# A change to a kernel

A Trainium2 kernel in Tile. Each change is traced through the code before it is run; then its result is given, and at the end why.

## The inputs

From the reference program:

~~~python
kernel_name = 'mk_pixart_seq_d1_seqx_r4_5fe24f'
~~~

The reference program's inputs, by name, type and shape:

~~~text
x: float32 [16, 256, 256]
cond_1024: float32 [16, 256]
ctx_1024: float32 [16, 256, 256]
L0_xcond_W_mod: float32 [256, 1536]
L0_xcond_b_mod: float32 [1536]
L0_xcond_W_qkv: float32 [256, 768]
L0_xcond_b_qkv: float32 [768]
L0_xcond_W_proj: float32 [256, 256]
L0_xcond_b_proj: float32 [256]
L0_xcond_W_qc: float32 [256, 256]
L0_xcond_b_qc: float32 [256]
L0_xcond_W_kvc: float32 [256, 512]
L0_xcond_b_kvc: float32 [512]
L0_xcond_W_cproj: float32 [256, 256]
L0_xcond_b_cproj: float32 [256]
L0_xcond_W_mlp1: float32 [256, 1024]
L0_xcond_b_mlp1: float32 [1024]
L0_xcond_W_mlp2: float32 [1024, 256]
L0_xcond_b_mlp2: float32 [256]
~~~

## The kernel

This version passes the check below. Parts that the changes do not touch are left out, as marked.

~~~python
from collections import defaultdict
from itertools import chain
from contextlib import ExitStack
import concourse.bass as bass
import concourse.tile as tile
from concourse import mybir
from concourse.masks import make_identity
from concourse._compat import with_exitstack
F32 = mybir.dt.float32
F32R = mybir.dt.float32r
AF = mybir.ActivationFunctionType
ALU = mybir.AluOpType
AX = mybir.AxisListType
P = 128
EPS = 1e-6
@with_exitstack
def pixart_block(
    ctx: ExitStack,
    tc: tile.TileContext,
    x, cond, ctxt,
    W_mod, b_mod, W_qkv, W_proj, b_proj, W_qc, W_kvc,
    W_cproj, b_cproj, W_mlp1, W_mlp2, b_mlp2, bias_rows,
    out,
):
    nc = tc.nc
    B, N, H = x.shape
    NH = 16
    HD = H // NH
    SCALE = HD ** -0.5
    NT = N // P
    KC = H // P
    MLP = W_mlp1.shape[1]
    NF = MLP // P
    class InOrder:
        def __init__(self, eng, on):
            self.eng, self.on = eng, on
        def __getattr__(self, op):
            f = getattr(self.eng, op)
            def issue(*a, **k):
                i = f(*a, **k)
                return tc.keep_in_program_order(i) if self.on else i
            return issue
    E_ = {'CUT': 8, 'LN': {'s': 'pool', 'c': 'pool', 'q': 'pool'}, 'ON': (1, 1, 1), 'L0': -16, 'L1': 1, 'S0': -7, 'A0': 0, 'T0': 1, 'S1': 5, 'A1': 7, 'L2': 9, 'T1': 9, 'S2': 32, 'AP': 23, 'DV': (0, 1), 'HP': (1, 0), 'BZ': {}, 'AV': {1: [(1, 2), (1, 3)], 9: [(0, 0), (0, 1)]}, 'AHEAD': (0, 0, 0, 0, 0, 2), 'TW': {(21, 6): 'cb', (23, 5): 'u0', (23, 7): 'u1', (25, 2): 'u2', (27, 3): 'u3', (27, 7): 'h2a', (28, 0): 'l2 h0p u5', (28, 2): 'h1p', (28, 4): 'h3p', (28, 7): 'u4 u6', (29, 0): 'l3d', (29, 1): 'l0', (29, 2): 'l1', (29, 7): 'h5p', (30, 1): 'u7 h6d h7p', (30, 3): 'h4p', (31, 1): 'l4 l6d', (31, 2): 'l5d x2', (31, 4): 'l7', (31, 7): 'b2'}, 'BE': 'G0 av P g0 A1 G1 G2 N1 F7 g1 S0 PF s2 G3 aT aL p2 a2 G4 x3 b3 S1 S2 T2 C r0 G5 S3 G6 S4 s3 CF x4 F8 g2 G7 S5 F9 p3 S6 G8 a3 r1 G9 F10 G10 T3 g3 b4 S7 s4 F11 S8 S9 F12 G11 p4 a4 F13 r2 S10 G12 x5', 'XP': 1, 'IL': 1, 'MF': 0, 'SH': 4, 'RAMP': 1, 'HA': 1, 'MP': 16, 'W': (7, 1, 0, 0), 'PRE': 'load z0kp silu b12 turn brow L0a z0qp L0b b4 L0d T0t hik scale lok sc1 lg L1a b5 T0h L1b T0l ld2 one0 shift b3 K0a bk hiq lc L1d lp L2a K0m loq K0h T1t K0y0p T1h K0l K0x0 bq hiv K0l0 T1l z1qp K0x1 K0l1 Q0a Q0m K1a K0y1p lov Q0h Q0l Q0x1 K1b Q0l0 bv z1kp V0a Q0l1 Q0x0 Q1a Q1b L2b Q1y0 K1x0 V0b K1l b9 Q0y0p Q0y1p Q1l', 'SL': {(-1, 0): 'L2c ld3 K1l0 K1y1', (-1, 1): 'Q1l0 T2t Q1y1 V1a T2h Q1x0 K1l1 K1x1 T2p', (-1, 2): 'wm V1b Q1x1 z2kp vone', (-1, 3): 'ga K1y0', (-1, 4): 'pb M0 Q1l1 ld4 gs L3a', (-1, 5): 'L3b L3p one1', (-1, 6): 'one2 K2a L3c K2m', (-1, 7): 'z2qp mods cb', (0, 0): 'gm lx sp0', (0, 2): 'sp1 sc2', (0, 3): 'sp3', (0, 6): 'sp2', (1, 4): 'sp4'}}
    PE = InOrder(nc.tensor, True)
    ACT, DVE, POOL, SP = (InOrder(e, True) for e in (nc.scalar, nc.vector, nc.gpsimd, nc.sync))
    const = ctx.enter_context(tc.tile_pool(name="const", bufs=1))
    work = ctx.enter_context(tc.tile_pool(name="work", bufs=2))
    dram = ctx.enter_context(tc.tile_pool(name="dram", bufs=2, space=bass.MemoryType.DRAM))
    psum = ctx.enter_context(tc.tile_pool(name="psum", bufs=2, space=bass.MemoryType.PSUM))
    LONG, SHORT = "gen", "tr"
    ps_turn = [0]
    def ps_gen(name, tag=None):
        if tag is None and ps_turn[0] is not None:
            ps_turn[0] ^= 1
            tag = (SHORT, LONG)[ps_turn[0]]
        tag = tag or SHORT
        return psum.tile([P, 512], F32, tag=tag, name=name, bufs=2)
    wz = const.tile([P, P], F32, name="wz")
    DVE.memset(wz, 0.0)
    ident = const.tile([P, P], F32, name="ident")
    make_identity(nc, ident)
    mhalf = const.tile([P, 2], F32, name="mhalf")
    POOL.memset(mhalf, -0.5)
    big = [const.tile([P, 2, 8, N], F32R, name=f"big{i}") for i in range(3)]
    vts = [const.tile([P, NT, NH, 32], F32, name=f"v{i}") for i in range(3)]
    mxs = [const.tile([P, 160], F32, name=f"mx{i}") for i in range(3)]
    for t_ in mxs:
        POOL.memset(t_, 0.0)
    wself = const.tile([P, 16, H], F32R, name="wself")
    ones = const.tile([8, N], F32, name="ones")
    DVE.memset(ones, 1.0)
    BMOD, BQKV, BQC, BKVC, BM1 = 0, 12, 18, 20, 24
    ct_ = work.tile([B, 2, H], F32, tag="qkh", name="c_sb", bufs=3)
    c_sb, th = ct_[:, 0], ct_[:, 1]
    SP.dma_start(c_sb, cond)
    X = {}
    def tok(ap, b):
        return ap[b].rearrange("(t p) h -> p t h", p=P)
    def load_x(b):
        X[b] = work.tile([P, NT, H], F32, tag="x", name=f"x_{b}", bufs=5)
        SP.dma_start(X[b], tok(x, b))
    brow = const.tile([32, P], F32, name="brow")
    def stage(w_ap, c0, name, tag="pt", bufs=5, t=None, q=SP):
        if t is None:
            t = work.tile([P, KC, H], F32, tag=tag, name=name, bufs=bufs)
        q.dma_start(t, w_ap[:, c0:c0 + H].rearrange("(k p) c -> p k c", p=P))
        return t
    def split(hi, lo, src, eng=POOL, hp=0):
        (DVE, POOL, ACT)[E_['HP'][hp]].tensor_copy(hi, src) if E_['HP'][hp] < 2 else ACT.copy(hi, src)
        eng.tensor_tensor(lo, src, hi, ALU.subtract)
    def wtile(name, c):
        return [const.tile([P, KC, c], F32R, name=f"{name}{s}") for s in ("h", "l")]
# ... lines 93 to 95 left out
    cpT = const.tile([P, 12, B], F32, name="cpT")
    bqkv = const.tile([P, 6, B], F32, name="bqkv")
    sc1 = const.tile([P, 2, 2, B], F32, name="sc1")
    bT = const.tile([P, 32], F32, name="bT")
    sT = const.tile([P, KC, B], F32, name="sT")
    cb = const.tile([P, H], F32, name="cb")
    gd = dram.tile([B, 4, H], F32, name="gd", bufs=1)
    cd = dram.tile([1, H], F32, name="cd", bufs=1)
    st = psum.tile([P, 2, 512], F32, tag="st", name="st", bufs=1)
    sp = [psum.tile([P, 512], F32, tag=f"s{r}", name=f"s{r}", bufs=1) for r in range(2)]
    spots = []
    def cols(dst, src, rhs, bias, name, pst=None):
        if pst is None:
            pst = st[:, len(spots) % 2, 2 * B * len(spots):]
# ... lines 110 to 119 left out
    def busy(n, where):
        for _ in range(n):
            PE.matmul(where[:, :P], wz, wz, start=True, stop=True)
    ts = [work.tile([P, 2, KC, H], F32, tag="pt", name=f"wf{i}", bufs=5) for i in range(3)]
    wm0, wm1, wk, wq, wv = (ts[i // 2][:, i % 2] for i in range(5))
    dummy = const.tile([P, 2], F32, name="dummy")
    def f_load():
        X[0] = work.tile([P, NT, H], F32, tag="x", name="x_0", bufs=5)
        ACT.dma_start(X[0], tok(x, 0))
        stage(W_mod, H, "", t=wm1)
        SP.dma_start(brow, bias_rows)
        stage(W_qkv, H, "", t=wk)
        stage(W_mod, 0, "", t=wm0)
        stage(W_qkv, 0, "", t=wq)
        load_x(1)
        stage(W_qkv, 2 * H, "", t=wv)
    def f_silu():
        ACT.activation(dummy, mhalf, AF.Tanh)
        ACT.activation(th, c_sb, AF.Tanh, scale=0.5)
        DVE.scalar_tensor_tensor(th, th, 1.0, c_sb, ALU.add, ALU.mult)
    def f_turn():
        pst = st[:, 1, 480:]
        for k in range(KC):
            PE.transpose(pst[:, k * B:(k + 1) * B], th[:, k * P:(k + 1) * P], ident[:B, :B])
        ACT.mul(sT.rearrange("p k b -> p (k b)"), pst[:, :KC * B], 0.5)
    def f_brow():
        pst = sp[1][:, :32]
        PE.transpose(pst[:, :32], brow, ident[:32, :32])
        ACT.copy(bT, pst[:, :32])
    def f_scale():
        cols(cpT[:, 2:4], [wm1], sT, bT[:, BMOD + 2:BMOD + 4], "scale")
    def f_sc1():
        DVE.tensor_scalar(sc1[:, 0], cpT[:, 2:4], 1.0, None, ALU.add)
    def f_shift():
        cols(cpT[:, 0:2], [wm0], sT, bT[:, BMOD:BMOD + 2], "shift")
    def f_b(i):
        w = (wq, wk, wv)[i]
        cols(bqkv[:, 2 * i:2 * i + 2], [w], cpT, bT[:, BQKV + 2 * i:BQKV + 2 * i + 2], "b" + "qkv"[i])
    def f_hi(i):
        ACT.copy((Wq, Wk, Wv)[i][0], (wq, wk, wv)[i])
    def f_lo(i):
        w = (Wq, Wk, Wv)[i]
        (POOL if i < 2 else DVE).tensor_tensor(w[1], (wq, wk, wv)[i], w[0], ALU.subtract)
    gA = []
    def f_loads_g():
        gb = work.tile([B, 2, 2, H], F32, tag="pt", name="gb", bufs=5)
        gA.extend([gb[:, 0], gb[:, 1], stage(W_mod, 2 * H, "wga", "g", 3)])
        SP.dma_start(gA[1][:, 0], b_mod[2 * H:3 * H].partition_broadcast(B))
    def f_loads_p():
        gA.append(stage(W_proj, 0, "wp_f", "g", 3))
        SP.dma_start(gA[1][:, 1], b_proj.partition_broadcast(B))
    cB = []
    def f_loads_c():
        cB.extend([const.tile([1, H], F32, name="bc"), stage(W_cproj, 0, "wcp_f", "x1", 7)])
        SP.dma_start(cB[0], b_cproj.partition_broadcast(1))
    def f_ga():
        pst = ps_gen("ps_ga")
        for k in range(KC):
            PE.matmul(pst[:B, :H], sT[:, k], gA[2][:, k], start=(k == 0), stop=(k == KC - 1))
        DVE.tensor_tensor(gA[0][:, 0], pst[:B, :H], gA[1][:, 0], ALU.add)
    def f_pb():
        pst = ps_gen("ps_pb")
        for k in range(KC):
            PE.matmul(pst[:B, :H], bqkv[:, 4 + k], gA[3][:, k], start=(k == 0), stop=(k == KC - 1))
        DVE.tensor_tensor(gA[0][:, 1], pst[:B, :H], gA[1][:, 1], ALU.add)
    def f_gs():
        POOL.tensor_tensor(gA[0][:, 1], gA[0][:, 1], gA[0][:, 0], ALU.mult)
        SP.dma_start(gd[:, 0:2], gA[0])
    def f_cb():
        pst = ps_gen("ps_cb")
        for k in range(KC):
            PE.matmul(pst[:1, :H], bT[:, BKVC + 2 + k:BKVC + 3 + k], cB[1][:, k],
                      start=(k == 0), stop=(k == KC - 1))
        DVE.tensor_tensor(cB[0], pst[:1, :H], cB[0], ALU.add)
        SP.dma_start(cd, cB[0])
    def f_loads_x():
        cB.extend([stage(W_kvc, 0, "wkc_f", "g", 3), stage(W_qc, 0, "wqc_f", "c", 2),
                   stage(W_kvc, H, "wvc_f", "x1", 7)])
    def f_split(i):
        w = (Wp, Wkc, Wqc, Wvc, Wcp)[i]
        split(w[0], w[1], (gA, cB, cB, cB, cB)[i][(3, 2, 3, 4, 1)[i]])
    wm = []
    def f_wm():
        wm.extend(stage(W_mod, c * H, f"wmod{c}", "x1", 7) for c in (3, 4))
        gm.append(stage(W_mod, 5 * H, "wmod5", "x1", 7))
        gm.append(work.tile([B, 2, H], F32, tag="x1", name="gB", bufs=7))
        SP.dma_start(gm[1][:, 0], b_mod[5 * H:6 * H].partition_broadcast(B))
        SP.dma_start(gm[1][:, 1], b_mlp2.partition_broadcast(B))
    gm = []
    def f_gm():
        w, gB = gm
        pst = ps_gen("ps_gm")
        for k in range(KC):
            PE.matmul(pst[:B, :H], sT[:, k], w[:, k], start=(k == 0), stop=(k == KC - 1))
        DVE.tensor_tensor(gB[:, 0], pst[:B, :H], gB[:, 0], ALU.add)
        POOL.tensor_tensor(gB[:, 1], gB[:, 1], gB[:, 0], ALU.mult)
        SP.dma_start(gd[:, 2:4], gB)
    def f_mods():
        cols(cpT[:, 6:10], wm, sT, bT[:, BMOD + 6:BMOD + 10], "mods", ps_gen("ps_mods"))
    def f_sc2():
        DVE.tensor_scalar(sc1[:, 1], cpT[:, 8:10], 1.0, None, ALU.add)
    class Box:
        pass
    def layernorm(src, name):
        o = Box()
        def stats():
            o.st = work.tile([P, NT, 6], F32, tag="bnst", name=f"st_{name}")
            for t in range(NT):
                DVE.bn_stats(o.st[:, t], src()[:, t])
        def rstd(power=True):
            o.mv = work.tile([P, NT, 2], F32, tag="bnmv", name=f"mv_{name}")
            for t in range(NT):
                DVE.bn_aggr(o.mv[:, t], o.st[:, t])
            o.rs = work.tile([P, NT], F32, tag="rstd", name=f"rs_{name}")
            if power:
                o.pow()
        def pow():
            POOL.tensor_scalar(o.rs, o.mv[:, :, 1], EPS, None, ALU.add)
            POOL.tensor_tensor(o.rs, o.rs, mhalf, ALU.pow)
        def apply(eng=E_['LN'].get(name[0])):
            o.xn = work.tile([P, NT, H], F32, tag="xn", name=f"xn_{name}", bufs=3)
            for t in range(NT):
                if eng == "act":
                    ACT.activation(o.xn[:, t], src()[:, t], AF.Identity, bias=o.nb[:, t:t + 1],
                                   scale=o.rs[:, t:t + 1])
                else:
                    (DVE if eng == "dve" else POOL).tensor_scalar(
                        o.xn[:, t], src()[:, t], o.mv[:, t, 0:1], o.rs[:, t:t + 1],
                        ALU.subtract, ALU.mult)
        def shift():
            o.nb = work.tile([P, NT], F32, tag="nb", name=f"nb_{name}")
            POOL.tensor_scalar(o.nb, o.mv[:, :, 0], -1.0, None, ALU.mult)
            POOL.tensor_tensor(o.nb, o.nb, o.rs, ALU.mult)
        o.steps, o.pow, o.shift = [stats, rstd, apply], pow, shift
        return o
    def whole(pieces, o):
        for i, p in enumerate(pieces):
            PE.transpose(o.ps[:, i * P:(i + 1) * P], p, ident)
    HALF = 0.53
    def after(name):
        gate = PE.nop()
        tc.add_manual_dep(gate.ins, name, mybir.DependencyInfo(
            mybir.DependencyClass.Sync, mybir.DependencyReason.DATA), reason="one bank, two halves of the array")
    def half_turns(pieces, o):
        done = []
        def half(h):
            rows = slice(64 * h, 64 * h + 64)
            for i, p in enumerate(pieces):
                if i == 0 and done:
                    after(done[0])
                ins = PE.transpose(o.ps[:, i * P + 64 * h:i * P + 64 * h + 64], p[rows], ident[rows, rows])
                if i == len(pieces) - 1:
                    done.append(ins.ins.name)
                yield HALF
        return half(0), half(1)
    def transposed(src, name, scale=None, pool=False, bias=None):
        o = Box()
        def pieces():
            o.ps = ps_gen(f"psT_{name}", SHORT)
            return [src()[:, t, f * P:(f + 1) * P] for f in range(KC) for t in range(NT)]
        def turn():
            whole(pieces(), o)
        def halves():
            return half_turns(pieces(), o)
        def evac():
            y = o.y = work.tile([P, KC, N], F32, tag="y", name=f"y_{name}", bufs=2)
            if scale is None:
                ACT.copy(y.rearrange("p k n -> p (k n)"), o.ps)
            else:
                for f in range(KC):
                    ACT.activation(y[:, f], o.ps[:, f * N:(f + 1) * N], AF.Identity, scale=scale[f],
                                   bias=bias[f] if bias else 0.0)
        def cut():
            hi = work.tile([P, KC, N], F32R, tag="xTh", name=f"xTh_{name}", bufs=5)
            lo = work.tile([P, KC, N], F32R, tag="xTl", name=f"xTl_{name}", bufs=5)
            o.xT = (hi, lo)
            POOL.tensor_copy(hi, o.y)
            POOL.tensor_tensor(lo, o.y, hi, ALU.subtract)
        def high():
            hi = work.tile([P, KC, N], F32R, tag="xTh", name=f"xTh_{name}", bufs=5)
            lo = work.tile([P, KC, N], F32R, tag="xTl", name=f"xTl_{name}", bufs=5)
            o.xT = (hi, lo)
            if scale is None:
                ACT.copy(hi.rearrange("p k n -> p (k n)"), o.ps)
            else:
                for f in range(KC):
                    ACT.activation(hi[:, f], o.ps[:, f * N:(f + 1) * N], AF.Identity, scale=scale[f])
        def low():
            hi, lo = o.xT
            if scale is None:
                DVE.tensor_tensor(lo.rearrange("p k n -> p (k n)"), o.ps,
                                  hi.rearrange("p k n -> p (k n)"), ALU.subtract)
            else:
                for f in range(KC):
                    DVE.scalar_tensor_tensor(lo[:, f], o.ps[:, f * N:(f + 1) * N], scale[f],
                                             hi[:, f], ALU.mult, ALU.subtract)
        def low_pool():
            hi, lo = o.xT
            y = work.tile([P, KC, N], F32, tag="y", name=f"y_{name}", bufs=2)
            if scale is None:
                ACT.copy(y.rearrange("p k n -> p (k n)"), o.ps)
            else:
                for f in range(KC):
                    ACT.activation(y[:, f], o.ps[:, f * N:(f + 1) * N], AF.Identity, scale=scale[f])
            POOL.tensor_tensor(lo, y, hi, ALU.subtract)
        o.parts = [turn, high, low]
        o.low_pool, o.low_dve = low_pool, low
        o.turn, o.high, o.low = turn, high, low_pool if pool else low
        o.halves, o.evac, o.cut = halves, evac, cut
        return o
    def mm3(dst, W, f, xT):
        n = 0
        for k in range(KC):
            for a, b in ((W[0], xT[0]), (W[0], xT[1]), (W[1], xT[0])):
                PE.matmul(dst, a[:, k, f * P:(f + 1) * P], b[:, k],
                          start=(n == 0), stop=(n == 3 * KC - 1))
                n += 1
    def mm3_tok(dst, xT, t, W, kn=KC, start=True, stop=True):
        n = 0
        for k in range(kn):
            for a, b in ((xT[0], W[0]), (xT[0], W[1]), (xT[1], W[0])):
                PE.matmul(dst, a[:, k, t * P:(t + 1) * P], b[:, k],
                          start=(start and n == 0), stop=(stop and n == 3 * kn - 1))
                n += 1
    def lane(o, half):
        rows = slice(half * 64, half * 64 + 64)
        if half:
# ... lines 347 to 363 left out
    def lane0(x):
        if x:
            x.ps, x.fresh = ps_gen(f"ps_{x.name}", LONG), True
        return lane(x, 0) if x else iter(())
    def lane1(y):
        return lane(y, 1) if y else iter(())
    def take(it, n):
        for _ in range(n):
            yield next(it, 1)
    def beside(a, b):
        ab, at = [chain(*a), chain(*b)], [0, 0]
        while min(at) < 1e9:
            i = at[1] < at[0]
            at[i] += next(ab[i], 1e9)
    def to_stack(W, src, bias, dst, which, name):
        o = Box()
        lo_row = (2, 1)[which]
        o.W, o.src, o.tok, o.name = W, src, False, name
        def first():
            o.ps = ps_gen(f"ps_{name}", LONG)
            mm3(o.ps[:, 0:N], W, 0, src.xT)
        def third():
            mm3(o.ps[:, N:], W, 1, src.xT)
        def second():
            third()
            high()
        def high():
            o.hi = work.tile([P, KC, N], F32R, tag="qkh", name=f"h_{name}", bufs=3)
            for f in range(KC):
                ACT.activation(o.hi[:, f], o.ps[:, f * N:(f + 1) * N], AF.Identity, bias=bias[f])
        def low():
            o.lo = work.tile([P, KC, N], F32R, tag="qkl", name=f"l_{name}", bufs=3)
            for f in range(KC):
                DVE.scalar_tensor_tensor(o.lo[:, f], o.ps[:, f * N:(f + 1) * N], bias[f], o.hi[:, f],
                                         ALU.add, ALU.subtract)
        def low_pool():
            o.lo = work.tile([P, KC, N], F32R, tag="qkl", name=f"l_{name}", bufs=3)
            y = work.tile([P, KC, N], F32, tag="A", name=f"y_{name}", bufs=1)
            for f in range(KC):
                ACT.activation(y[:, f], o.ps[:, f * N:(f + 1) * N], AF.Identity, bias=bias[f])
            POOL.tensor_tensor(o.lo, y, o.hi, ALU.subtract)
        def send(f, part, q=SP):
            row = f * 64 + ((0, 3 - lo_row)[part] if part < 2 else lo_row)
            q.dma_start(dst[row:row + 4 * HD - 3:4].bitcast(F32), (o.hi if part < 2 else o.lo)[:, f].bitcast(F32))
        def send_all():
            for part in range(3):
                for f in range(KC):
                    send(f, part)
# ... lines 412 to 419 left out
        return o
    def to_v(W, src, vt, name):
        o = Box()
        o.W, o.src, o.tok, o.name = W, src, True, f"v_{name}"
        def first():
            o.ps = ps_gen(f"psv_{name}", SHORT)
            mm3_tok(o.ps[:, 0:H], src.xT, 0, W)
        def second():
            mm3_tok(o.ps[:, H:], src.xT, 1, W)
            keep()
        def keep():
            ACT.copy(vt[:, :, :, 0:HD], o.ps.rearrange("p (t h i) -> p t h i", t=NT, h=NH))
# ... lines 432 to 435 left out
    G = {}
    X2d = dram.tile([B, N, H], F32, name="x2d", bufs=1)
    def load(u):
        if u.kind == "s":
            load_x(u.b)
        elif u.kind == "m":
            mlp_load(u.b)
        else:
            u.ct = work.tile([P, NT, H], F32, tag="c", name=f"c_{u.b}")
            SP.dma_start(u.ct, tok(ctxt, u.b))
    def bc_t(ap):
        return ap.unsqueeze(1).to_broadcast([P, NT, H])
    def build_pre(u):
        b = u.b
        u.mx = mxs[u.n % 3]
        if u.kind == "s":
            ln = layernorm(lambda: X[b], f"s{b}")
            u.ln = [ln]
            T = transposed(lambda: ln.xn, f"s{b}", [sc1[:, 0, f, b:b + 1] for f in range(KC)])
# ... lines 455 to 458 left out
        else:
            lc = layernorm(lambda: u.ct, f"c{b}")
            lx = layernorm(lambda: X1[b], f"q{b}")
            u.ln = [lc, lx]
            Tc = transposed(lambda: lc.xn, f"c{b}", pool=True)
            Tx = transposed(lambda: lx.xn, f"q{b}", pool=True)
            u.T = [Tc, Tx]
            u.K = to_stack(Wkc, Tc, [bT[:, BKVC + f:BKVC + f + 1] for f in range(KC)], u.k, 1, f"kc{b}")
            u.Q = to_stack(Wqc, Tx, [bT[:, BQC + f:BQC + f + 1] for f in range(KC)], u.q, 0, f"qc{b}")
            u.V = to_v(Wvc, Tc, u.v, f"c{b}")
    def build_post(u):
        b, name = u.b, f"{u.kind}{u.b}"
        W = Wp if u.kind == "s" else Wcp
        o = Box()
        def begin():
            if u.kind == "c":
                return
            G[b] = work.tile([P, 2, H], F32, tag="g", name=f"g_{b}", bufs=3)
            SP.dma_start(G[b].rearrange("p a h -> p (a h)"),
                         gd[b, 0:2].rearrange("a h -> (a h)").partition_broadcast(P))
        def gate():
            if u.kind == "c":
                return
            o.xg = work.tile([P, NT, H], F32, tag="x1", name=f"xg_{b}", bufs=7)
            POOL.tensor_tensor(o.xg, X[b], bc_t(G[b][:, 1]), ALU.add)
        def pieces(hf):
            o.ps = ps_gen(f"psA{hf}_{name}", SHORT)
            return [u.oT[hf][:, r, t * P:(t + 1) * P] for t in range(NT) for r in range(2)]
        def turn(hf):
            whole(pieces(hf), o)
        def halves(hf):
            return half_turns(pieces(hf), o)
        def norm(hf):
            if hf == 0:
                o.A = work.tile([P, NT, H], F32, tag="A", name=f"A_{name}", bufs=1)
            pv = o.ps.rearrange("p (x h c) -> p x h c", x=4, h=4)
            rc = work.tile([P, 4, 4, 1], F32, tag="rc", name=f"rc{hf}_{name}")
            DVE.reciprocal(rc, pv[:, :, :, HD:HD + 1])
            A = o.A.rearrange("p t (r f) -> p (t r) f", r=2)[:, :, 64 * hf:64 * hf + 64]
            DVE.tensor_tensor(A.rearrange("p x (h i) -> p x h i", h=4),
                              pv[:, :, :, 0:HD], rc.to_broadcast([P, 4, 4, HD]), ALU.mult)
        aT = transposed(lambda: o.A, f"a{name}", pool=True)
        def proj(half):
            if half == 0:
                o.ps = ps_gen(f"psP_{name}")
            for t in range(NT):
                for k in range(KC):
                    for a, b in (((1, 0),) if half else ((0, 0), (0, 1))):
                        PE.matmul(o.ps[:, t * H:(t + 1) * H], aT.xT[a][:, k, t * P:(t + 1) * P], W[b][:, k],
                                  start=(half == t == k == b == 0), stop=(half == 1 and t == NT - 1 and k == KC - 1),
                                  skip_group_check=True)
        def end():
            t1 = work.tile([P, NT, H], F32, tag="t1", name=f"t1_{name}")
            o.t1 = t1
            ACT.copy(t1.rearrange("p t h -> p (t h)"), o.ps)
        def add():
            t1 = o.t1
            if u.kind == "s":
                POOL.tensor_tensor(t1, t1, bc_t(G[b][:, 0]), ALU.mult)
                X1[b] = o.xg
                POOL.tensor_tensor(X1[b], o.xg, t1, ALU.add)
            else:
                POOL.tensor_tensor(t1, t1, X1[b], ALU.add)
                o.out = t1
        def store():
            if u.kind == "c":
                SP.dma_start(tok(X2d, b), o.out)
        def finish():
            o.out = work.tile([P, NT, H], F32, tag="t1", name=f"t1_{name}")
            DVE.tensor_tensor(o.out.rearrange("p t h -> p (t h)"), o.ps,
                              X1[b].rearrange("p t h -> p (t h)"), ALU.add)
            store()
        o.finish = finish
        o.W, o.src, o.tok, o.name = W, aT, True, f"P_{name}"
        o.aT, o.begin, o.gate, o.turn, o.norm, o.proj, o.end, o.add, o.store = aT, begin, gate, turn, norm, proj, end, add, store
        u.post, o.halves, o.n = o, halves, u.n
    def heads(g):
        return [(par, 2 * g + j) for j in range(2) for par in range(2)]
    turn_of_s = [0]
    def side(home, r):
        return home[r] if isinstance(home, (list, tuple)) else home[:, r]
    def s_tile(u, g, par, t, bank=None, home=sp):
        alone = bank is None
        if alone:
# ... lines 543 to 545 left out
        for j in range(2):
            PE.matmul(side(home, bank)[:, j * N:(j + 1) * N],
                      u.q[par * 64:par * 64 + 63, 2 * g + j, t * P:(t + 1) * P],
                      u.k[par * 64:par * 64 + 63, 2 * g + j, :], start=True, stop=True)
            if j == 0:
                yield 1
        mx = u.mx[:, 128 * (g // 2):128 * (g // 2) + 16].rearrange("p (r a t) -> p r a t", r=2, a=4)
        a = slice(2 * (g % 2), 2 * (g % 2) + 2)
        if alone or apart:
            DVE.tensor_reduce(mx[:, par, a, t], side(home, bank).rearrange("p (j n) -> p j n", j=2),
                              AX.X, ALU.max)
        elif bank == 1:
            DVE.tensor_reduce(mx[:, :, a, t], home.rearrange("p r (j n) -> p r j n", j=2),
                              AX.X, ALU.max)
        yield 1
    def m_part(u, hf):
        u.pm = ps_gen(f"psm_{u.n}_{hf}", SHORT)
        PE.transpose(u.pm[:, :P], u.mx[:, 32 * hf:32 * hf + P], ident)
        m_send(u, hf)
    def m_halves(u, hf):
        o = Box()
        o.ps = u.pm = ps_gen(f"psm_{u.n}_{hf}", SHORT)
        return half_turns([u.mx[:, 32 * hf:32 * hf + P]], o)
    def m_send(u, hf):
        m = work.tile([P, P], F32R, tag="m", name=f"m_{u.n}_{hf}", bufs=1)
        at = 96 * hf
        ACT.mul(m[at:at + 16], u.pm[at:at + 16, :P], -1.0)
        SP.dma_start(u.q[63:128:64, 4 * hf:4 * hf + 4, :].bitcast(F32), m[at:at + 16].bitcast(F32))
    def t_part(u, pair, par, st):
        for c in range(NT):
            PE.matmul(side(st, par)[:, c * N:(c + 1) * N],
                      u.k[par * 64:par * 64 + 64, pair, c * P:(c + 1) * P],
                      u.q[par * 64:par * 64 + 64, pair, :], start=True, stop=True)
            if c == 0:
                yield 1
        yield 1
    def exp(u, pair, st):
        u.pt[pair] = work.tile([P, 2, NT, N], F32, tag="pt", name=f"pt_{u.n}_{pair}", bufs=5)
        if isinstance(st, list):
            for r in range(2):
                ACT.activation(u.pt[pair][:, r].rearrange("p c n -> p (c n)"), st[r], AF.Exp, scale=SCALE)
            return
        ACT.activation(u.pt[pair].rearrange("p r c n -> p (r c n)"), st.rearrange("p r n -> p (r n)"),
                       AF.Exp, scale=SCALE)
    later = []
    def exps():
        for f in later:
            f()
        later.clear()
    def in_turn(*pieces):
        for _ in range(2):
            for f in pieces:
                next(f)
    def av_part(u, g):
        if g % 2 == 0:
            u.po = ps_gen(f"o_{u.n}_{g}", SHORT).rearrange("p (g n) -> p g n", g=2)
        for c in range(NT):
            for h in range(4):
                par, pair = g % 2, g // 2 * 4 + h
                PE.matmul(u.po[h * 32:(h + 1) * 32, g % 2], u.v[:, c, par * 8 + pair], u.pt[pair][:, par, c],
                          start=(c == 0), stop=(c == NT - 1), tile_position=(0, h * 32))
        if g % 2 == 1:
            oT = work.tile([P, 2, N], F32, tag="oT", name=f"oT_{u.n}_{g}")
            last = u.n == nu - 1 and g == 3
            (DVE.tensor_copy if last else ACT.copy)(oT.rearrange("p g n -> p (g n)"),
                                                    u.po.rearrange("p g n -> p (g n)"))
            u.oT.append(oT)
    seq = [("s", b) for b in range(5)]
    for b in range(B):
        if b + 5 < B:
            seq.append(("s", b + 5))
        seq.append(("c", b))
    units = []
    for n, (kind, b) in enumerate(seq):
        u = Box()
        u.n, u.kind, u.b = n, kind, b
        u.qk, u.v = big[n % 3], vts[n % 3]
        u.q, u.k = u.qk[:, 0], u.qk[:, 1]
        u.oT, u.pt = [], {}
        units.append(u)
    nu = len(units)
    M = {}
    def mlp_load(b):
        m = M[b] = M.get(b) or Box()
        if not hasattr(m, "h"):
            m.h, m.hT, m.kept = {}, {}, []
        m.xt = work.tile([P, NT, H], F32, tag="x" if b > 1 else "c", name=f"x2_{b}", bufs=5 if b > 1 else 2)
        SP.dma_start(m.xt, tok(X2d, b))
        m.ln = layernorm(lambda: m.xt, f"m{b}")
    def mlp_bias(b):
        POOL.tensor_tensor(M[b].xt, M[b].xt, bc_t(cb), ALU.add)
    def mlp_stats(b, power=False):
        M[b].ln.steps[0]()
        M[b].ln.steps[1](power)
    def mlp_apply(b):
        M[b].ln.steps[2]("dve")
    def mlp_gates(b):
        m = M[b]
        m.g = work.tile([P, 2, H], F32, tag="g", name=f"gm_{b}", bufs=3)
        SP.dma_start(m.g.rearrange("p a h -> p (a h)"),
                     gd[b, 2:4].rearrange("a h -> (a h)").partition_broadcast(P))
    def mlp_residual(b):
        m = M[b]
        m.xg = work.tile([P, NT, H], F32, tag="x1", name=f"xmg_{b}", bufs=7)
        DVE.tensor_tensor(m.xg, m.xt, bc_t(m.g[:, 1]), ALU.add)
    def mlp_T(b):
        m = M[b]
        pst = ps_gen(f"psT_m{b}", SHORT)
        for f in range(KC):
            for t in range(NT):
                PE.transpose(pst[:, f * N + t * P:f * N + (t + 1) * P],
                             m.ln.xn[:, t, f * P:(f + 1) * P], ident)
        y = work.tile([P, KC, N], F32, tag="y", name=f"xTf_m{b}", bufs=2)
        hi, lo = (Wkc, Wqc)[b % 2]
        for f in range(KC):
            DVE.tensor_scalar(y[:, f], pst[:, f * N:(f + 1) * N], sc1[:, 1, f, b:b + 1],
                              cpT[:, 6 + f, b:b + 1], ALU.mult, ALU.add)
        if b in E_['DV']:
            DVE.tensor_copy(hi, y)
# ... lines 665 to 670 left out
    TURN = 6
    def mlp_turn(b):
        m = M[b]
        m.z = work.tile([P, 4, KC, NT * 32], F32, tag="xn", name=f"z_{b}", bufs=3)
        m.y = work.tile([P, 4, KC, NT * 32], F32, tag="y", name=f"yT_{b}", bufs=2)
        for t in range(NT):
            DVE.transpose(m.z[:, :, :, 32 * t:32 * t + 32].rearrange("p j k c -> p k j c"),
                          m.ln.xn[:, t].rearrange("p (k c j) -> p k j c", k=KC, j=4))
        for a in range(4):
            SP.dma_start(m.y[:, a].rearrange("p k c -> p (k c)"),
                         m.z[32 * a:32 * a + 32].rearrange("r j k c -> r j (k c)"))
    def mlp_turned(b):
        m = M[b]
        hi, lo = m.xT = (Wkc, Wqc)[b % 2]
        for f in range(KC):
            DVE.tensor_scalar(m.z[:, :, f], m.y[:, :, f], sc1[:, 1, f, b:b + 1],
                              cpT[:, 6 + f, b:b + 1], ALU.mult, ALU.add)
        y = m.z.rearrange("p a k c -> p k a c")
        hi, lo = [w.rearrange("p k (a c) -> p k a c", a=4) for w in (hi, lo)]
        DVE.tensor_copy(hi, y)
        DVE.tensor_tensor(lo, y, hi, ALU.subtract)
    NCH = NF // 2
    def mlp_first(b, c):
        ph = ps_gen(f"ph_{b}_{c}", LONG).rearrange("p (j n) -> p j n", j=2)
        for j in range(2):
            mm3(ph[:, j], W1, 2 * c + j, M[b].xT)
        M[b].h[c] = ph
    def to_hidden(b, c, src, park):
        o = Box()
        o.W, o.src, o.tok, o.name = [w[:, :, c * 2 * P:(c + 1) * 2 * P] for w in W1], src, False, f"h_{b}_{c}"
        def keep():
            kept = park() if callable(park) else park
            for j in range(2):
                f = BM1 + 2 * c + j
                ACT.activation(kept[:, j], o.ps[:, j * N:(j + 1) * N], AF.Identity, bias=bT[:, f:f + 1])
            M[b].h[c] = kept
            M[b].kept.append(c)
# ... lines 708 to 710 left out
    def ahead_of_mlp(n, b):
        u = Box()
        u.n, u.kind, u.b = n, "m", b
        m = M[b] = M.get(b) or Box()
        if not hasattr(m, "h"):
            m.h, m.hT, m.kept = {}, {}, []
        return u
    def mlp_gelu(b, c):
# ... lines 719 to 722 left out
        hf, hh, hl = [work.tile([P, 2, N], t, tag=tag, name=f"{n}_{b}_{c}", bufs=bufs)
# ... lines 724 to 737 left out
    def mlp_second(b, c):
# ... lines 739 to 742 left out
        done = c == NCH - 1
        if done:
            t1 = work.tile([P, NT, H], F32, tag="t1", name=f"mt_{b}")
            y = work.tile([P, NT, H], F32, tag="x1", name=f"y_{b}", bufs=7)
# ... lines 747 to 764 left out
    def tail_word(w):
# ... lines 766 to 772 left out
        if c == "u":
            if j < 4:
                wf[j] = stage(W_mlp1, j * H, f"w1_{j}", "x")
            else:
                wf[j] = work.tile([P, 2, H], F32, tag="x", name=f"w2_{j}", bufs=5)
# ... lines 778 to 787 left out
    at = defaultdict(list)
    u0, u1 = units[:2]
    def one_rows(i):
        for par in range(2):
            SP.dma_start(big[i][par * 64 + 63:par * 64 + 64, 1].bitcast(F32), ones)
# ... lines 793 to 839 left out
    for i in range(5):
        word[f"sp{i}"] = lambda i=i: f_split(i)
    word["vone"] = lambda: [POOL.memset(v[:, :, :, HD:], 1.0) for v in vts]
    for n, f in (("load", f_load), ("silu", f_silu), ("turn", f_turn), ("brow", f_brow),
                 ("scale", f_scale), ("sc1", f_sc1), ("shift", f_shift),
                 ("lg", f_loads_g), ("lp", f_loads_p), ("lc", f_loads_c), ("lx", f_loads_x),
                 ("ga", f_ga), ("pb", f_pb), ("gs", f_gs), ("cb", f_cb),
                 ("wm", f_wm), ("mods", f_mods), ("sc2", f_sc2), ("gm", f_gm)):
        word[n] = f
    for i in range(3):
        for n, f in (("b", f_b), ("hi", f_hi), ("lo", f_lo)):
            word[n + "qkv"[i]] = lambda f=f, i=i: f(i)
    for w in E_['PRE'].split():
        word[w]()
    for p, ws in E_['SL'].items():
        at[p] += [word[w] for w in ws.split()]
    ACT.on, POOL.on, SP.on = E_['ON']
    tail = []
    for i in range(3):
        b = i if i < 2 else 0
        u = ahead_of_mlp(nu + i, b)
        u.T, u.ln = [], []
        if i < 2:
            u.ln = [layernorm(lambda b=b: M[b].xt, f"m{b}")]
            u.T = [transposed(lambda u=u: u.ln[0].xn, f"m{b}", [sc1[:, 1, f, b:b + 1] for f in range(KC)],
                              bias=[cpT[:, 6 + f, b:b + 1] for f in range(KC)])]
            M[b].src = u.T[0]
        places = (("g", 3), ("g", 3), ("x1", 7)), (("x1", 7), 0, 1), (None,)
        def park(i, c):
            tag = places[i][c]
            if isinstance(tag, tuple):
                return lambda: work.tile([P, 2, N], F32, tag=tag[0], name=f"hk_{i}_{c}", bufs=tag[1])
            return tag if tag is None else vts[2].rearrange("p t (a h) i -> p t a (h i)", a=2)[:, tag]
        u.K = to_hidden(b, 0 if i < 2 else 3, M[b].src, park(i, 0))
        if i < 2:
            u.Q, u.V = to_hidden(b, 1, M[b].src, park(i, 1)), to_hidden(b, 2, M[b].src, park(i, 2))
        tail.append(u)
    def unit(n):
        return units[n] if 0 <= n < nu else None
    def later_unit(n):
        return tail[n - nu] if nu <= n < nu + len(tail) else unit(n)
    def visit(n, k, home=sp):
        v, e = unit(n + 1), k
        s = t = none
        if v:
            s = [s_tile(v, e // 2, par, e % 2, par, home) for par in range(2)]
        if n >= 0:
            bank = sp if n == nu - 1 and k % 2 else st
            t = [t_part(units[n], k, par, bank) for par in range(2)]
            later.append(lambda: exp(units[n], k, bank))
        return s, t
    none = (), ()
    PLAN = [
        ("kh", "s t m1", "m1 t s", "m1s kH E o1 add gate kl"),
        ("c1", "s t Q12", "t P2 s P10", "L1 ld kL E"),
        ("", "s t T pe A1 V3", "s t Q4 T A1 Q1", "hadd E L2 Te Tc c2"),
        ("", "s t V9", "Q1 t s Q6", "E n1"),
        ("qh store", "s t", "s t qH", "E L3 o0 ql qL"),
        ("", "t s a E m0 K6", "t s V4 a m0 V2", "ae ac m0s e5 lc s1"),
        ("", "s t K1 A0 K5 U E", "V2 t s V4 U A0", "begin e6 Vk Ue s6"),
        ("", "s t P12", "K2 t s K1 K9", "E n0 Uc s7 e7"),
    ]
    lanes = {}
    def beat(n, k):
        if n < 0:
            s, t = visit(n, k, (st, sp)[k % 2])
            beside([s[0]], [s[1]])
            return
        cur, prev, nxt = unit(n), unit(n - 1), unit(n + 1)
        q2, q3, q4 = (v if v and v.n >= m else None
                      for v, m in zip(map(later_unit, (n + 2, n + 3, n + 4)), (1, 2, 3)))
        p1, p2, p3 = (v and v.post for v in map(unit, (n - 1, n - 2, n - 3)))
        whole_p = prev and prev.n == nu - 2
        if p2 and p2.n > nu - 3:
            p2 = None
        if p3 and p3.n > nu - 4:
            p3 = None
        lc = q4 if q4 and q4.kind == "c" else None
        ls = q4 if q4 and q4.kind in ("s", "m") and q4.ln else None
        lx = q3 if q3 and q3.kind == "c" else None
        late = lx and lx.b in (0, B - 2, B - 1)
        early = lc if lc and lc.b not in (0, B - 2, B - 1) else None
        c5 = unit(n + 5)
        ln = lambda v, i: lambda *a: v.ln[i].steps
        def attention(v, hf):
            if v:
                av_part(v, 2 * hf)
                av_part(v, 2 * hf + 1)
        on = lambda v, f: f if v else lambda: None
        T1 = lx and (lx.T[1],)
        do = {
            "E": exps, "o1": lambda: attention(prev, 1), "o0": lambda: attention(cur, 0),
            "kh": on(q2, lambda: q2.K.high()), "kl": on(q2, lambda: q2.K.low()),
            "kH": on(q2, lambda: q2.K.send_high()), "kL": on(q2, lambda: q2.K.send_low()),
            "qh": on(q2 and hasattr(q2, "Q"), lambda: q2.Q.high()), "ql": on(q2 and hasattr(q2, "Q"), lambda: q2.Q.low()),
            "qH": on(q2 and hasattr(q2, "Q"), lambda: q2.Q.send_high()), "qL": on(q2 and hasattr(q2, "Q"), lambda: q2.Q.send_low()),
            "Vk": on(q2 and hasattr(q2, "V"), lambda: q2.V.keep()),
            "m1s": lambda: m_send(cur, 1), "m0s": on(nxt, lambda: m_send(nxt, 0)),
            "Te": on(q3 and q3.T, lambda: q3.T[0].evac()), "Tc": on(q3 and q3.T, lambda: q3.T[0].cut()),
            "Ue": on(lx, lambda: lx.T[1].evac()), "Uc": on(lx, lambda: lx.T[1].cut()),
            "ae": on(p1, lambda: p1.aT.evac()), "ac": on(p1, lambda: p1.aT.cut()),
            "n1": on(p1, lambda: p1.norm(1)), "n0": lambda: cur.post.norm(0),
            "pe": on(p2, lambda: p2.end()), "hadd": on(p2 and (p2.n == nu - 3), lambda: (p2.add(), p2.store())),
            "add": on(p3, lambda: p3.add()), "gate": on(p1, lambda: p1.gate()),
            "store": on(p3, lambda: p3.store()), "begin": lambda: cur.post.begin(),
            "ld": on(ls and n > 0, lambda: load(ls)),
            "lc": on(c5 and c5.kind == "c", lambda: load(c5)),
            "c1": on(lc, lambda: lc.ln[0].steps[0]()),
            "c2": on(lc or ls and ls.kind == "m", lambda: [f() for f in lc.ln[0].steps[1:]] if lc else mlp_bias(ls.b)),
            "s1": on(ls, lambda: ls.ln[0].steps[0]()),
            "s6": on(ls, lambda: ls.ln[0].steps[1]()),
            "s7": on(ls, lambda: ls.ln[0].steps[2]()),
            "e5": on(early, lambda: early.ln[1].steps[0]()),
            "e6": on(early, lambda: early.ln[1].steps[1]()),
            "e7": on(early, lambda: early.ln[1].steps[2]()),
            "L1": on(late, lambda: lx.ln[1].steps[0]()), "L2": on(late, lambda: (lx.ln[1].steps[1](), lx.ln[1].shift())),
            "L3": on(late, lambda: lx.ln[1].steps[2]("act")),
        }
        turn = {
            "m1": lambda: m_halves(cur, 1), "m0": on(nxt, lambda: m_halves(nxt, 0)),
            "T": on(q3 and q3.T, lambda: q3.T[0].halves()),
            "U": on(lx, lambda: lx.T[1].halves()),
            "A1": on(p1, lambda: p1.halves(1)), "A0": lambda: cur.post.halves(0),
            "a": on(p1, lambda: p1.aT.halves()),
        }
        on_x = {"Q": (q2, "Q"), "V": (q2, "V"), "K": (q3, "K"), "P": (None if whole_p else p1, None)}
        on_y = {"Q": (q2, "Q"), "V": (q2, "V"), "K": (q3, "K"), "P": (p2, None)}
        def piece(word, i, visits, made):
            c, num = word[0], word[1:]
            if word in visits:
                yield from visits[word][i]
            elif word in do:
                do[word]()
            elif c in on_x and num:
                v, f = (on_x, on_y)[i][c]
                if v and (f is None or hasattr(v, f)):
                    key = (v if f is None else getattr(v, f)), i
                    if key not in lanes:
                        lanes[key] = (lane0, lane1)[i](key[0])
                    yield from take(lanes[key], int(num))
                else:
                    yield from [1] * int(num)
            else:
                if word not in made:
                    made[word] = turn[word]() or none
                yield from made[word][i]
        before, x, y, then = PLAN[k]
        for w in before.split():
            do[w]()
        home = sp
        s, t = visit(n, k, home)
        made = {}
        xs, ys = ([piece(w, i, {"s": s, "t": t}, made) for w in (x, y)[i].split()] for i in range(2))
        beside(xs, ys)
        for w in then.split():
            do[w]()
    ps_turn[0] = None
    for n in range(-1, nu):
        ACT.on = E_['ON'][0] or n >= nu - 1
        for k in range(8):
            beat(n, k)
            for f in at[n, k]:
                f()
            for w in E_['TW'].get((n, k), "").split():
                tail_word(w)
    last, o, q = units[-1], units[-1].post, units[-2].post
    chunks = [(b, c) for b in range(B) for c in range(NCH)]
    M[0].h[3] = tail[2].K.ps.rearrange("p (j n) -> p j n", j=2)
    for b in range(2):
        M[b].xT = M[b].src.xT
    done = {
        "av": lambda: (av_part(last, 2), av_part(last, 3)), "P": lambda: (q.proj(0), q.proj(1)), "PF": q.finish,
        "A1": lambda: o.turn(1), "N1": lambda: o.norm(1), "aT": o.aT.turn, "aL": lambda: (o.aT.high(), o.aT.low_dve()),
        "C": lambda: (o.proj(0), o.proj(1)), "CF": o.finish,
    }
    ACT.on = True
    for w in E_['BE'].split():
        done[w]() if w in done else tail_word(w)
    for i, (b, c) in list(enumerate(chunks))[12:]:
        ACT.on = i < E_['AP']
        by_dma = [d if d < B and d >= TURN else None for d in range(b + 1, b + 4)]
# ... lines 1021 to 1054 left out
_P = 'L0_xcond_'
_INS = ['x', 'cond_1024', 'ctx_1024'] + [_P + n for n in (
    'W_mod', 'b_mod', 'W_qkv', 'W_proj', 'b_proj', 'W_qc', 'W_kvc',
    'W_cproj', 'b_cproj', 'W_mlp1', 'W_mlp2', 'b_mlp2')] + ['bias_rows']
_OUTS = [((16, 256, 256), 'float32')]
def _layout(inputs):
    import numpy as _np
    def heads_inner(a):
        s = a.shape
        return a.reshape(s[:-1] + (s[-1] // 128, 8, 16)).swapaxes(-1, -2).reshape(s)
# ... lines 1065 to 1072 left out
def kernel(**inputs):
# ... lines 1074 to 1080 left out
    for name, a in _layout(inputs).items():
        arrays[f"in_{name}_dram"] = a
        args.append(nc.dram_tensor(f"in_{name}_dram", a.shape, _mybir.dt.from_np(a.dtype), kind="ExternalInput").ap())
    for i, (shape, dtype) in enumerate(_OUTS):
        dt = _mybir.dt.from_np(_np.dtype(dtype))
        args.append(nc.dram_tensor(f"out_{i}_dram", shape, dt, kind="ExternalOutput").ap())
# ... lines 1087 to 1091 left out
~~~

## The check

Each version is built for the chip and then run in the instruction-level simulator with its race detector on. The run must end, and the outputs must be finite and agree with the reference within bounds. A version can fail by a data race, a semaphore race, a deadlock, NaN or inf, wrong values, a read of memory that it has not written, or a refusal by the build. The simulator fills memory that was never written with NaN and refuses most reads of bytes that still belong to an earlier tile. Tile gives a tile its slot at its first write; tiles of one tag take their slots in the order in which the code first writes them, while other ready work may be reordered; a deadlock over slots is found when the kernel is built.

## Change 1, to the kernel above

~~~diff
--- before.py
+++ after.py
@@ -197,7 +197,17 @@
                    stage(W_kvc, H, "wvc_f", "x1", 7)])
     def f_split(i):
         w = (Wp, Wkc, Wqc, Wvc, Wcp)[i]
-        split(w[0], w[1], (gA, cB, cB, cB, cB)[i][(3, 2, 3, 4, 1)[i]])
+        if i in (0, 4):
+            f_rows(i // 4)
+        split(w[0], w[1], turned[i] if i in turned else cB[(0, 2, 3, 4)[i]])
+    turned = {}
+    def f_rows(i):
+        w_ap = (W_proj, W_cproj)[i]
+        t = turned[4 * i] = work.tile([P, KC, H], F32, tag="x1", name=f"wrow{i}", bufs=7)
+        src = w_ap.rearrange("(a k g r) c -> k g a r c", a=2, k=2, g=2)
+        for k in range(KC):
+            for g in range(2):
+                SP.dma_start(t[64 * g:64 * g + 64, k], src[k, g])
     wm = []
     def f_wm():
         wm.extend(stage(W_mod, c * H, f"wmod{c}", "x1", 7) for c in (3, 4))
@@ -491,12 +501,11 @@
         def norm(hf):
             if hf == 0:
                 o.A = work.tile([P, NT, H], F32, tag="A", name=f"A_{name}", bufs=1)
-            pv = o.ps.rearrange("p (x h c) -> p x h c", x=4, h=4)
-            rc = work.tile([P, 4, 4, 1], F32, tag="rc", name=f"rc{hf}_{name}")
+            pv = o.ps.rearrange("p (t g c) -> p t g c", t=NT, g=8)
+            rc = work.tile([P, NT, 8, 1], F32, tag="rc", name=f"rc{hf}_{name}")
             DVE.reciprocal(rc, pv[:, :, :, HD:HD + 1])
-            A = o.A.rearrange("p t (r f) -> p (t r) f", r=2)[:, :, 64 * hf:64 * hf + 64]
-            DVE.tensor_tensor(A.rearrange("p x (h i) -> p x h i", h=4),
-                              pv[:, :, :, 0:HD], rc.to_broadcast([P, 4, 4, HD]), ALU.mult)
+            A = o.A[:, :, P * hf:P * hf + P].rearrange("p t (g i) -> p t g i", g=8)
+            DVE.tensor_tensor(A, pv[:, :, :, 0:HD], rc.to_broadcast([P, NT, 8, HD]), ALU.mult)
         aT = transposed(lambda: o.A, f"a{name}", pool=True)
         def proj(half):
             if half == 0:
@@ -596,20 +605,35 @@
         for _ in range(2):
             for f in pieces:
                 next(f)
-    def av_part(u, g):
-        if g % 2 == 0:
-            u.po = ps_gen(f"o_{u.n}_{g}", SHORT).rearrange("p (g n) -> p g n", g=2)
-        for c in range(NT):
-            for h in range(4):
-                par, pair = g % 2, g // 2 * 4 + h
-                PE.matmul(u.po[h * 32:(h + 1) * 32, g % 2], u.v[:, c, par * 8 + pair], u.pt[pair][:, par, c],
-                          start=(c == 0), stop=(c == NT - 1), tile_position=(0, h * 32))
-        if g % 2 == 1:
-            oT = work.tile([P, 2, N], F32, tag="oT", name=f"oT_{u.n}_{g}")
-            last = u.n == nu - 1 and g == 3
-            (DVE.tensor_copy if last else ACT.copy)(oT.rearrange("p g n -> p (g n)"),
-                                                    u.po.rearrange("p g n -> p (g n)"))
-            u.oT.append(oT)
+    def av_halves(u, i):
+        po = ps_gen(f"o_{u.n}_{i}", SHORT)
+        done = []
+        def half(hf):
+            rows = slice(64 * hf, 64 * hf + 64)
+            if hf:
+                after(done[0])
+            for c in range(NT):
+                for j in range(4):
+                    par, pair = j // 2, 2 * i + j % 2
+                    ins = PE.matmul(po[32 * j:32 * j + 32, :N], u.v[rows, c, par * 8 + pair], u.pt[pair][rows, par, c],
+                                    start=(hf == c == 0), stop=(hf == 1 and c == NT - 1),
+                                    tile_position=(64 * hf, 32 * j), skip_group_check=True)
+                    if c == NT - 1 and j == 3:
+                        done.append(ins.ins.name)
+                    yield OCOST
+        u.po[i] = po
+        return half(0), half(1)
+    def av_keep(u, i):
+        if i % 2 == 0:
+            u.oT.append(work.tile([P, 2, N], F32, tag="oT", name=f"oT_{u.n}_{i}"))
+        last = u.n == nu - 1 and i == 3
+        (DVE.tensor_copy if last else ACT.copy)(u.oT[i // 2][:, i % 2], u.po[i][:, :N])
+    def av_all(u, i):
+        for h in av_halves(u, i):
+            for _ in h:
+                pass
+        av_keep(u, i)
+    OCOST = 0.91
     seq = [("s", b) for b in range(5)]
     for b in range(B):
         if b + 5 < B:
@@ -621,7 +645,7 @@
         u.n, u.kind, u.b = n, kind, b
         u.qk, u.v = big[n % 3], vts[n % 3]
         u.q, u.k = u.qk[:, 0], u.qk[:, 1]
-        u.oT, u.pt = [], {}
+        u.oT, u.pt, u.po = [], {}, {}
         units.append(u)
     nu = len(units)
     M = {}
@@ -890,14 +914,14 @@
         return s, t
     none = (), ()
     PLAN = [
-        ("kh", "s t m1", "m1 t s", "m1s kH E o1 add gate kl"),
-        ("c1", "s t Q12", "t P2 s P10", "L1 ld kL E"),
-        ("", "s t T pe A1 V3", "s t Q4 T A1 Q1", "hadd E L2 Te Tc c2"),
-        ("", "s t V9", "Q1 t s Q6", "E n1"),
-        ("qh store", "s t", "s t qH", "E L3 o0 ql qL"),
-        ("", "t s a E m0 K6", "t s V4 a m0 V2", "ae ac m0s e5 lc s1"),
-        ("", "s t K1 A0 K5 U E", "V2 t s V4 U A0", "begin e6 Vk Ue s6"),
-        ("", "s t P12", "K2 t s K1 K9", "E n0 Uc s7 e7"),
+        ("kh", "s t m1", "m1 t s", "m1s kH E add gate kl"),
+        ("c1", "s t O3 Q6", "t P2 s P7 O3", "L1 ld kL E k3"),
+        ("", "s t Q6 T pe A1 V3", "s t P3 T A1", "hadd E L2 Te Tc c2"),
+        ("", "s O0 t V9", "Q5 t s Q7 O0", "E n1 k0"),
+        ("qh store", "s t", "s t qH", "E L3 ql qL"),
+        ("", "t s O1 a E m0 K6", "t s V4 m0 V4 O1 a", "ae ac m0s e5 lc s1 k1"),
+        ("", "s t K1 A0 K5 U E", "V2 t s V2 U A0", "begin e6 Vk Ue s6"),
+        ("", "s t O2 P12", "K2 t s K1 K9 O2", "E n0 Uc s7 e7 k2"),
     ]
     lanes = {}
     def beat(n, k):
@@ -921,14 +945,10 @@
         early = lc if lc and lc.b not in (0, B - 2, B - 1) else None
         c5 = unit(n + 5)
         ln = lambda v, i: lambda *a: v.ln[i].steps
-        def attention(v, hf):
-            if v:
-                av_part(v, 2 * hf)
-                av_part(v, 2 * hf + 1)
         on = lambda v, f: f if v else lambda: None
         T1 = lx and (lx.T[1],)
         do = {
-            "E": exps, "o1": lambda: attention(prev, 1), "o0": lambda: attention(cur, 0),
+            "E": exps, "k3": on(prev, lambda: av_keep(prev, 3)), **{f"k{i}": lambda i=i: av_keep(cur, i) for i in range(3)},
             "kh": on(q2, lambda: q2.K.high()), "kl": on(q2, lambda: q2.K.low()),
             "kH": on(q2, lambda: q2.K.send_high()), "kL": on(q2, lambda: q2.K.send_low()),
             "qh": on(q2 and hasattr(q2, "Q"), lambda: q2.Q.high()), "ql": on(q2 and hasattr(q2, "Q"), lambda: q2.Q.low()),
@@ -961,6 +981,7 @@
             "U": on(lx, lambda: lx.T[1].halves()),
             "A1": on(p1, lambda: p1.halves(1)), "A0": lambda: cur.post.halves(0),
             "a": on(p1, lambda: p1.aT.halves()),
+            "O3": on(prev, lambda: av_halves(prev, 3)), **{f"O{i}": lambda i=i: av_halves(cur, i) for i in range(3)},
         }
         on_x = {"Q": (q2, "Q"), "V": (q2, "V"), "K": (q3, "K"), "P": (None if whole_p else p1, None)}
         on_y = {"Q": (q2, "Q"), "V": (q2, "V"), "K": (q3, "K"), "P": (p2, None)}
@@ -1008,7 +1029,7 @@
     for b in range(2):
         M[b].xT = M[b].src.xT
     done = {
-        "av": lambda: (av_part(last, 2), av_part(last, 3)), "P": lambda: (q.proj(0), q.proj(1)), "PF": q.finish,
+        "av": lambda: av_all(last, 3), "P": lambda: (q.proj(0), q.proj(1)), "PF": q.finish,
         "A1": lambda: o.turn(1), "N1": lambda: o.norm(1), "aT": o.aT.turn, "aL": lambda: (o.aT.high(), o.aT.low_dve()),
         "C": lambda: (o.proj(0), o.proj(1)), "CF": o.finish,
     }
~~~

### Trace

1. Hunks in order.
 - `f_split`, `turned`, `f_rows`: weights 0 and 4 get a second load with permuted rows, in tag "x1" (7 slots), four SP DMAs each.
 - `norm`: views of `o.ps`, `rc` and `o.A` change.
 - `av_part` becomes `av_halves` / `av_keep` / `av_all`: four PSUM tiles per unit, tag "tr", where there were two, each written by two row tiles.
 - `u.po` becomes a dict.
 - `PLAN`: O0 to O3 enter the interleaved lists of beats 3, 5, 7, 1, with k0 to k3 in `then`; P, Q and V counts move.
 - `do` and `turn` gain the new words; in `done`, "av" covers only i=3.

2. Do the permuted rows match the new feature order? In `av_halves`, po rows 32j hold head `par*8+pair` with par=j//2 and pair=2i+j%2. `av_keep` puts i at oT[i//2][:, i%2], and `pieces(hf)` takes r=i%2, so psum columns are t, then g=4r+j, then c. `norm` writes A column 128hf+64r+32par+16(j%2)+element. The natural row is 128par+64hf+32r+16(j%2)+element. `"(a k g r) c -> k g a r c"` with a=par, k=hf, g=r puts natural row 128a+64k+32g+r' at partition 64g+32a+r', chunk k. They agree. Example: i=3, j=3 is head 15, natural row 240; A column 128+64+32+16=240. Closed.

3. Are the unpermuted weights still right for the bias products? `f_pb` reads gA[3] and `f_cb` reads cB[1], neither touched. The other splits use `cB[(0, 2, 3, 4)[i]]`: i=1 gives cB[2] (wkc), 2 gives wqc, 3 gives wvc, as before. The DMA's [64,256] destination against a [2,32,256] source has 16384 elements on both sides.

4. Is "x1" overfull? First writes: wcp_f, three wmods and gB (5), wvc_f at (0,0) (6), wrow0 (7). xg_0 at n=1 comes after `cb` and `mods` at (-1,7) and `gm` at (0,0), whose tiles then have no later reader; wcp_f is no longer needed by sp4. wrow4 at (1,4) finds further freed slots. Closed.

5. Does accumulation across row tiles hold? `start=(hf == c == 0)` clears each 32-partition quadrant once, since column tile j writes only quadrant j. The remaining 3 matmuls per j add. The Trainium skill says two row tiles writing one bank at once collide; `after(done[0])` waits on the last matmul of half 0 before half 1. The skill also states that matmuls complete in program order, so that last one covers its predecessors. Lists must keep half 0 (lane x) finished before half 1 (lane y) starts, or `done[0]` is an empty index. With cost 0.91 and 8 matmuls a half takes 7.28. Lane's own yields are left out; taking about 1 each, as `[1] * int(num)` does: beat 1, x ends O3 at 11.28 and y starts near 13; beat 3, 9.28 against 16; beat 7, 11.28 against 16; beat 5, 11.28 against about 12.53. Ordered in each.

6. Are oT values ready? k0 (beat 3) and k1 (beat 5 `then`) precede A0 in beat 6; k2 (beat 7) and k3 (next unit's beat 1) precede A1 in beat 2. Tag oT has two slots, and i even opens each. In the tail, "av" does i=3 after k2 ran in the last unit's beat 7. Closed.

7. How many "tr" tiles are live per beat? PSUM is full: st 2 banks, s0 and s1 2, gen 2, tr 2, total 8. `ps_gen(..., SHORT)` gives "tr" with bufs=2.
 - Beat 0: m1, read by m1s. Beat 1: O3, read by k3 in the same `then`.
 - Beat 2: T and A1; Te frees T at its end. Beat 3: A1 still live, O0 takes T's slot; n1 and k0 free both.
 - Beat 6: A0 and U; Ue frees U. Beat 7: A0 and O2; n0 and k2 free both.
 - Beat 5: O1, a and m0, three tiles: `av_halves`, `aT.halves` through `pieces()` with SHORT, and `m_halves` with SHORT. Their readers, ae, m0s and k1, all stand in `then`.

8. Can the third tile of beat 5 still get a slot because an earlier one is read meanwhile? Run n=1, where p1, cur and nxt all exist. x is `"t s O1 a E m0 K6"`, y is `"t s V4 m0 V4 O1 a"`. Both reach cost 4. x starts O1 half 0 at 4, first write: slot one. y does V4 to 8, then its half of m0, first write: slot two. y continues V4 to about 12.53. x finishes O1 half 0 at 11.28 and issues the first transpose of `a`: the third tile.
 For a slot, O1 or m0 must be released, after all its accessors. O1's half 1 is issued by y only from 12.53, up to about 19.8. m0's other half is issued by x only after its half of `a`. Both are therefore later than `a`'s first write on PE.

9. May PE run those later writes first? `PE = InOrder(nc.tensor, True)` passes every PE instruction to `tc.keep_in_program_order`. So `a`'s first transpose must precede O1's half 1 and m0's x half, while it waits for a release that needs one of them, plus ACT's k1 or m0s after it. ACT is also in order (`'ON': (1, 1, 1)`), with ae, which needs `a` whole, before m0s and k1. The cycle closes twice over.

10. Does this depend on the hidden lane costs? m0's x half follows `a` in list x whatever the costs. O1's half 1 cannot start before half 0 ends, and `beside` alternates on cost, so x reaches `a` within a step or two, before eight matmuls of half 1. The old beat 5 had only `a` and m0, two tiles for two slots. At n=0 p1 is None, so `a` is absent and the beat passes; n=1 is the first to stall.

11. Weighing: weights, indices, accumulation and x1 slots close. The beat 5 demand for three "tr" slots, with PE in program order, leaves an unsatisfiable wait on every schedule, and it would be met when the slots are assigned in the build, before any value or race is looked at. The forecast is a deadlock over PSUM slots.

Verdict before the run: it deadlocks (chance of passing: 5 in 100).

### Result

The version deadlocked.

~~~text
DeadlockException: Deadlock detected!
Tile psT_as0_1121 (needed by I-1122, InstMatmult from kernel.py::40) is waiting for a slot of tag 'tr' of pool 'psum' (bufs=2); all of that tag's slots are held by o_1_1_1102, psm_2_0_1113.
If the tiles on a line above must be live at the same time, raise bufs= for their tag or give some of them another tag.
  line 1108, in kernel: with _tile.TileContext(nc, schedule_with_timeline_sim=True) as tc:
~~~

## Trying a fix

Steps 7 to 10 found this: at n=1, beat 5, `psT_as0_1121` (`a`, I-1122) waits for tag 'tr', bufs=2, held by `o_1_1_1102` (O1) and `psm_2_0_1113` (m0). A repair must close O1 before `a` and m0 open; beat 4 has no 'tr' tile.

~~~diff
--- before.py
+++ after.py
@@ -919,6 +919,6 @@
         ("", "s t Q6 T pe A1 V3", "s t P3 T A1", "hadd E L2 Te Tc c2"),
         ("", "s O0 t V9", "Q5 t s Q7 O0", "E n1 k0"),
-        ("qh store", "s t", "s t qH", "E L3 ql qL"),
-        ("", "t s O1 a E m0 K6", "t s V4 m0 V4 O1 a", "ae ac m0s e5 lc s1 k1"),
+        ("qh store", "O1 s t", "s t qH V8 O1", "E L3 k1 ql qL"),
+        ("", "t s a E m0 K6", "t s V4 a m0", "ae ac m0s e5 lc s1"),
         ("", "s t K1 A0 K5 U E", "V2 t s V2 U A0", "begin e6 Vk Ue s6"),
         ("", "s t O2 P12", "K2 t s K1 K9 O2", "E n0 Uc s7 e7 k2"),
~~~

O1 reads pairs 2 and 3, whose exps are issued by the end of beat 3, and k1 frees it before beat 5, which again has two tiles. Half 0 ends at 7.28; half 1 starts near 12, or 10 in the last unit. V finishes its likely 12 steps in beat 5, and beat 6 keeps its words as pacing. The risks are the hidden lane costs and a race or value fault that the build never reached. Chance of passing: 70 in 100.

The patched version passed the check.

The run confirms the repair for the check, though not on a chip. It cures the fault: `k1` frees O1 before beat 5 opens `a` and m0. "A repair must close O1 before `a` and m0 open" says too much, since moving `a` out of the beat would also do. O1 no longer runs beside K6, and the V words of beat 6 likely only pace; that rests on left-out lane code. Beats 2, 3, 6 and 7 hold two tiles.

## Why change 1 failed

A tile gives its slot back only after all its accessors. On an engine kept in program order, an instruction that waits for a slot therefore must not stand before work that the release needs. The slot rule is Tile's; PE's order comes from `PE = InOrder(nc.tensor, True)`, and the count from `bufs=2`.

Before the change, beat 5 opened only `a` and m0, and the attention output was written and copied in the closing lists of beats 0 and 4, away from both.

On a chip. The build stops while the instructions are being ordered, so no program exists and nothing reaches a chip.

The trace in hindsight. The forecast was right, and by the real cause. Steps 7 to 9 hold and decide the case: the count of three, the order of first writes at n=1, and the cycle through PE's program order. The lane yields behind steps 5 and 8 are left out and assumed to be about 1 each; with m0 holding a slot when `a` waits, as the message shows, the cycle through m0 does not need them, since m0's x half follows `a` in list x. The failing build settles nothing on the permuted weights, the accumulation across row tiles or the x1 slots. The patched version keeps those lines and passes, so for the check it closes those doubts.

To carry over. When work that opens a tile is moved among other work, count the tiles of each tag live between first write and last accessor against `bufs`, and check whether the instruction that frees a slot is queued behind the one that needs it on an engine kept in program order.
